# Bidirectional state-space block with feed-forward layer, then softmax attention per image

A Trainium2 kernel in raw Bass, and a series of changes to it. Each change is traced through the code, then its result is given.

`layer0` walks 32 tiles of 512 tokens in a skewed pipeline: iteration k runs the `OWN` steps of tile k, the `NEXT` steps of tile k+1 and the `BACK` steps of tile k-1 over 48 ticks. PE, ACT, Pool and the vector engine read the same tick tables in their own programs, and SP moves tiles between HBM and SBUF. PSUM is divided into three front banks, two back banks and three decay banks, reused in job order. Semaphore counts such as `front_full`, `front_out`, `back_full` and `back_dve`, computed from a step's place in the tables, and `dec_full`, computed from the pair and its tick, order sharing between engines. `layer1` then runs attention per image over the stored keys, queries and values, with values and probabilities held as a high and a low part, and adds the scaled result to the stored residual.

## The inputs

The reference program's inputs, by name, type and shape:

~~~text
x: float32 [4, 64, 64, 256]
L0_conv_norm_g: float32 [256]
L0_conv_norm_b: float32 [256]
L0_conv_in_proj_W: float32 [256, 768]
L0_conv_fwd_xproj_W: float32 [384, 64]
L0_conv_fwd_dt_W: float32 [48, 384]
L0_conv_fwd_dt_b: float32 [384]
L0_conv_fwd_A_log: float32 [384, 8]
L0_conv_fwd_D: float32 [384]
L0_conv_bwd_xproj_W: float32 [384, 64]
L0_conv_bwd_dt_W: float32 [48, 384]
L0_conv_bwd_dt_b: float32 [384]
L0_conv_bwd_A_log: float32 [384, 8]
L0_conv_bwd_D: float32 [384]
L0_conv_dw_kernel: float32 [3, 3, 1, 384]
L0_conv_pw_W: float32 [384, 384]
L0_conv_gate: float32 [384]
L0_conv_out_W: float32 [384, 256]
L0_conv_norm2_g: float32 [256]
L0_conv_norm2_b: float32 [256]
L0_conv_fuse_W1: float32 [256, 512]
L0_conv_fuse_b1: float32 [512]
L0_conv_fuse_W2: float32 [512, 256]
L0_conv_fuse_b2: float32 [256]
L1_conv_Wf: float32 [256, 32]
L1_conv_bf: float32 [32]
L1_conv_Wg: float32 [256, 32]
L1_conv_bg: float32 [32]
L1_conv_Wh: float32 [256, 256]
L1_conv_bh: float32 [256]
L1_conv_Wo: float32 [256, 256]
L1_conv_bo: float32 [256]
L1_conv_gamma: float32 [1]
~~~

## The kernel

This version passes the check below. Parts that the changes do not touch are left out, as marked.

~~~python
from contextlib import ExitStack
import concourse.bass as bass
from concourse import mybir
ALU = mybir.AluOpType
ACT = mybir.ActivationFunctionType
AX = mybir.AxisListType
F32 = mybir.dt.float32
F32R = mybir.dt.float32r
P = 128
B, H, W, C = 4, 64, 64, 256
INNER = 384
STATES = 8
RANK = 48
CK = C // 8
EPS = 1e-5
KB = C // P
CB = INNER // P
TOK = 512
TILES = B * H * W // TOK
PER_IMAGE = H * W // TOK
ROWS = TOK // W
T = 4
SPLIT = 3 * CK
TICKS = 48
OWN = {
    0: ["dtb0"], 1: ["dtb1"], 2: ["dtb2"], 3: ["z0"], 4: ["z1"], 5: ["z2"],
    8: ["conv0a"], 9: ["conv0b"], 11: ["conv0c"], 12: ["utb0", "utb1"], 13: ["utb2", "utb3"],
    14: ["conv1a"], 15: ["conv1b"], 17: ["conv1c"], 20: ["conv2a"], 21: ["conv2b"], 22: ["conv2c"],
    26: ["pw0"], 28: ["pw1"], 30: ["pw2"],
}
NEXT = {
    8: ["ln1_stats"], 9: ["ln1_mean"], 12: ["ln1_std"], 14: ["ln1_rstd"], 15: ["ln1_shift"], 16: ["ln1_norm"],
    19: ["xnt0", "xnt1", "xnth"], 23: ["proj"], 24: ["bct"], 25: ["gd_mul"], 26: ["gd_sum"],
    31: ["inx0"], 32: ["inx1"], 33: ["inx2", "inx3"], 34: ["inx4"], 35: ["inx5"],
    36: ["dtf0"], 37: ["dtf1"], 38: ["dtf2"], 42: ["utf0"], 43: ["utf1"], 44: ["utf2"], 45: ["utf3"],
}
BACK = {
    0: ["yt0"], 1: ["yt1"], 2: ["yt2"], 6: ["out0"], 7: ["out1"], 10: ["ln2_stats"], 11: ["ln2_mean"],
    12: ["ln2_std"], 13: ["ln2_rstd"], 14: ["ln2_shift"], 15: ["ln2_norm"], 16: ["h2t0"], 18: ["h2t1"],
    24: ["w10"], 25: ["w11"], 27: ["w12"], 29: ["w13"], 34: ["w20"], 37: ["w21"],
    39: ["x1t0"], 40: ["x1t1"], 42: ["fg0"], 44: ["v0"], 46: ["v1"],
}
DECAYS_AT = [0, 6, 12, 18, 24, 31, 36, 42]
def steps_in_order(*tables):
    return [s for tick in range(TICKS) for table in tables for s in table.get(tick, [])]
NOT_PSUM = ("ln1", "ln2", "gd")
def psum_jobs(*tables):
    return [s.removesuffix("c") for s in steps_in_order(*tables)
            if not s.startswith(NOT_PSUM) and not (s.startswith("conv") and s[-1] in "ab")]
NEXT_JOBS, OWN_JOBS, FRONT_JOBS = psum_jobs(NEXT), psum_jobs(OWN), psum_jobs(OWN, NEXT)
BACK_JOBS = psum_jobs(BACK)
FRONT_BANKS, BACK_BANKS, DECAY_BANKS = 3, 2, 3
BY_DVE = ("yt", "out", "w2", "v")
SPLIT_JOBS = 3
PAIR_OPS = [["p1a"], ["p1b", "s1a"], ["s1b", "p2a", "y1a"], ["p2b", "s2a", "y1b"], ["p3a", "s2b", "y2a"],
            ["p3b", "y3a", "y2b", "y3b"]]
PAIR_LIST = [op for tick in PAIR_OPS for op in tick]
PAIRS = STATES // 2
FIRST_OPS = 2
DIR_OPS = PAIRS * len(PAIR_LIST) + FIRST_OPS
TILE_OPS = 2 * DIR_OPS
FILLS = 6
def exact(k):
    return isinstance(k, int)
def iteration_of(tile, step):
    return tile - 1 if step in NEXT_JOBS else tile
def jobs_of(it):
    if exact(it) and it == -1:
        return NEXT_JOBS
    return OWN_JOBS if exact(it) and it == TILES - 1 else FRONT_JOBS
def jobs_before(it):
    return 0 if exact(it) and it == -1 else len(FRONT_JOBS) * it + len(NEXT_JOBS)
def front_job(tile, step):
    it = iteration_of(tile, step)
    return jobs_before(it) + jobs_of(it).index(step) + 1
def front_bank(tile, step):
    return jobs_of(iteration_of(tile, step)).index(step) % FRONT_BANKS
def bank_user_before(tile, step):
    it = iteration_of(tile, step)
    at = jobs_of(it).index(step)
    if at >= FRONT_BANKS:
        return jobs_before(it) + at - FRONT_BANKS + 1, jobs_of(it)[at - FRONT_BANKS]
    if exact(it) and it == -1:
        return None, None
    jobs = jobs_of(it - 1) if exact(it) else FRONT_JOBS
    last = max(j for j in range(len(jobs)) if j % FRONT_BANKS == at)
    return jobs_before(it) - len(jobs) + last + 1, jobs[last]
def back_job(g, step):
    return len(BACK_JOBS) * g + BACK_JOBS.index(step) + 1
def emptied(g, step):
    dve = step.startswith(BY_DVE)
    same = [s for s in BACK_JOBS if s.startswith(BY_DVE) == dve]
    return dve, len(same) * g + same.index(step) + 1
def state_op(k, d, pair, op):
    at = PAIR_LIST.index(op) + 1
    if pair > 0:
        at += FIRST_OPS
    else:
        at += (PAIR_LIST.index(op) >= 1) + (PAIR_LIST.index(op) >= 3)
    return TILE_OPS * k + DIR_OPS * d + pair * len(PAIR_LIST) + at
def token_of(d, j):
    return j if d == 0 else T - 1 - j
def layer0(nc, keep, x, w, f_d, g_d, v_d, xres_d):
    ctx = ExitStack()
    with ctx:
        def sb(name, shape, dt=F32):
            return ctx.enter_context(nc.sbuf_tensor(name, shape, dt))
        def sem(name):
            return ctx.enter_context(nc.semaphore(name))
# ... lines 110 to 136 left out
        eps = sb("eps", [P, 1])
        edge = sb("edge", [P, 2 * TILES])
        b2_bc = sb("b2_bc", [P, C])
        res_bc = keep["res_bc"]
# ... lines 141 to 162 left out
        conv_sb = y_ch
        xb = sb("xb", [P, T, C])
        stats2 = sb("stats2", [P, T, 6])
        mv2 = sb("mv2", [P, T, 2])
# ... lines 167 to 175 left out
        psF = [ctx.enter_context(nc.psum_tensor(f"psF{i}", [P, 512], F32)) for i in range(FRONT_BANKS)]
        psB = [ctx.enter_context(nc.psum_tensor(f"psB{i}", [P, 512], F32)) for i in range(BACK_BANKS)]
        psD = [ctx.enter_context(nc.psum_tensor(f"psD{i}", [P, 512], F32)) for i in range(DECAY_BANKS)]
        prepare(nc, w, locals())
        x_tok = x.rearrange("b (j wr dr) (wc dc) c -> (b j) dr dc wr wc c", wr=ROWS // 2, dr=2, dc=2)
        x_row = x.rearrange("b h w c -> (b h) w c")
        x_loaded = sem("x_loaded")
# ... lines 183 to 196 left out
        y_half = sem("y_half")
        xb_loaded = sem("xb_loaded")
        stats2_ok = sem("stats2_ok")
        std2_ok = sem("std2_ok")
        bias2_ok = sem("bias2_ok")
        back_full = sem("back_full")
        back_dve = sem("back_dve")
        back_act = sem("back_act")
        fg_high = sem("fg_high")
        fg_ok = sem("fg_ok")
        v_high = sem("v_high")
        fg_stored = sem("fg_stored")
        v_stored = sem("v_stored")
        res_stored = sem("res_stored")
        apart = sem("apart")
        def ticks(k, part):
            for tick in range(TICKS):
                todo = []
                if part in ("all", "tail", "noback"):
                    todo += [(s, k, "own") for s in OWN.get(tick, [])]
                if part in ("all", "front", "noback"):
                    todo += [(s, k + 1, "next") for s in NEXT.get(tick, [])]
                if part in ("all", "tail", "back"):
                    todo += [(s, k - 1, "back") for s in BACK.get(tick, [])]
                yield tick, todo
        def iterations(eng, body, after=2):
            body(-1, 1, "front")
            body(0, 0, "noback")
            body(1, 1, "all")
            with eng.Fori(0, (TILES - 2 - after) // 2) as j:
                body(2 * j + 2, 0, "all")
                body(2 * j + 3, 1, "all")
            for k in range(TILES - after, TILES - 1):
                body(k, k % 2, "all")
            body(TILES - 1, 1, "tail")
            body(TILES, 0, "back")
        block = ctx.enter_context(nc.Block())
        @block.sync
        def _(sp):
            def load_front(f):
                for t in range(T):
                    sp.dma_start(xf[:, t, :], x_tok[f, t // 2, t % 2]).then_inc(x_loaded, 16)
                above = 0 if exact(f) and f == 0 else ROWS * f - 1
                below = B * H - 1 if exact(f) and f == TILES - 1 else ROWS * f + ROWS
                sp.dma_start(xf[0:W, T, :], x_row[above]).then_inc(x_loaded, 16)
                sp.dma_start(xf[W:P, T, :], x_row[below]).then_inc(x_loaded, 16)
            load_front(0)
            def body(k, par, part):
                g = k - 1
                if part in ("all", "tail", "back"):
                    if not exact(g) or g > 0:
                        sp.wait_ge(res_stored, 16 * g)
                        sp.wait_ge(back_full, back_job(g - 1, "x1t1"))
                    for t in range(T):
                        sp.dma_start(xb[:, t, :], x_tok[g, t // 2, t % 2]).then_inc(xb_loaded, 16)
                if part in ("all", "front", "noback") and not (exact(k) and k + 2 > TILES - 1):
                    sp.wait_ge(front_full, front_job(k + 1, "xnth"))
                    load_front(k + 2)
                if part in ("all", "tail", "back"):
                    sp.wait_ge(back_dve, emptied(g, "w21")[1])
                    sp.dma_start(xres_d[g], xb[:, :, :]).then_inc(res_stored, 16)
                    sp.wait_ge(fg_ok, g + 1)
                    for dst, r0, parts in ((f_d, 0, (fg_hi, fg_hi, fg_lo)), (g_d, CK, (fg_hi, fg_lo, fg_hi))):
                        for i, src in enumerate(parts):
                            sp.dma_start(dst[g, i * CK:(i + 1) * CK, :],
                                         src[r0:r0 + CK, :].bitcast(F32)).then_inc(fg_stored, 16)
                    for i in range(2):
                        sp.wait_ge(back_dve, emptied(g, f"v{i}")[1])
                        sp.dma_start(v_d[g, :, 2 * i:2 * i + 2, :], v_st[:, i, :, :].bitcast(F32)).then_inc(v_stored, 16)
            iterations(sp, body, after=4)
            sp.wait_ge(res_stored, 16 * TILES)
            sp.wait_ge(fg_stored, 96 * TILES)
            sp.wait_ge(v_stored, 32 * TILES)
        @block.tensor
        def _(pe):
            def turn(out, in_):
                return pe.transpose(out, in_, ident[:, :])
            def front(step, f, par):
                if step.startswith(NOT_PSUM):
                    return
                kind, i = (step, "") if step in ("proj", "bct", "xnth") else (step[:-1], step[-1])
                job = step
                if step.startswith("conv"):
                    kind, i = "conv", step[4]
                    job = "conv" + i
                bank = psF[front_bank(f, job)]
                n, user = bank_user_before(f, job)
                if n is not None and not (kind == "conv" and step[-1] != "a"):
                    pe.wait_ge(front_out, n)
                    if user.startswith("xnt"):
                        pe.wait_ge(split_ok, SPLIT_JOBS * (iteration_of(f, job) + 2))
                if kind == "xnt":
                    if i == "0":
                        pe.wait_ge(stats1_ok, 5 * f + 5)
                    for t in range(T):
                        mm = turn(bank[:, t * P:(t + 1) * P], xf[:, t, int(i) * P:int(i) * P + P])
                elif kind == "xnth":
                    for kb in range(KB):
                        mm = turn(bank[:, kb * P:(kb + 1) * P], xf[:, T, kb * P:(kb + 1) * P])
                elif kind in ("inx", "z", "proj"):
                    if kind == "inx":
                        cb, dr = int(i) // 2, int(i) % 2
                        outs, src = bank[:, 0:TOK // 2 + W], [x[:, :, dr, :] for x in xnt]
                        wts = [x[:, :, cb * P:(cb + 1) * P] for x in in_w]
                    else:
                        outs = bank[:, :].rearrange("p (h n) -> p h n", h=2)
                        src = [x[:, :, :, 0:TOK // 2] for x in xnt]
                        c0 = INNER + int(i or 0) * P
                        wts = xproj_w if kind == "proj" else [x[:, :, c0:c0 + P] for x in in_w]
                    if kind == "proj":
                        pe.wait_ge(split_ok, SPLIT_JOBS * (f + 1))
                    for n, (a, b) in enumerate(((0, 0), (0, 1), (1, 0))):
                        for kb in range(KB):
                            mm = pe.matmul(outs, wts[a][:, kb, :], src[b][:, kb],
                                           start=n == 0 and kb == 0, stop=n == 2 and kb == KB - 1)
                elif kind == "bct":
                    pe.wait_ge(front_out, front_job(f, "proj"))
                    for t in range(T):
                        mm = turn(bank[:, t * P:(t + 1) * P], proj_sb[:, t * P:(t + 1) * P])
# ... lines 316 to 345 left out
                mm.then_inc(front_full, 1)
            def back(step, g, par):
                if step.startswith(NOT_PSUM):
                    return
# ... lines 350 to 352 left out
                if at >= BACK_BANKS:
                    dve, n = emptied(g, BACK_JOBS[at - BACK_BANKS])
                    pe.wait_ge(back_dve if dve else back_act, n)
                elif not (exact(g) and g == 0):
                    last = max(j for j in range(len(BACK_JOBS)) if j % BACK_BANKS == at % BACK_BANKS)
                    dve, n = emptied(g - 1, BACK_JOBS[last])
                    pe.wait_ge(back_dve if dve else back_act, n)
# ... lines 360 to 364 left out
                elif kind == "out":
                    if i == 0:
                        pe.wait_ge(back_dve, emptied(g, "yt2")[1])
                    for t in range(2):
                        for cb in range(CB):
# ... lines 370 to 377 left out
                elif kind == "w1":
                    if i == 0:
                        pe.wait_ge(back_act, emptied(g, "h2t1")[1])
                    for kb in range(KB):
                        mm = pe.matmul(bank[:, :], w1[:, kb, i * P:(i + 1) * P], xt[:, kb, :],
                                       start=kb == 0, stop=kb == KB - 1)
                elif kind == "w2":
                    if i == 0:
                        pe.wait_ge(back_act, emptied(g, "w13")[1])
                    for t in range(2):
                        for fb in range(2 * KB):
# ... lines 389 to 391 left out
                elif kind == "x1t":
                    if i == 0:
                        pe.wait_ge(back_dve, emptied(g, "w21")[1])
                    for t in range(T):
                        mm = turn(bank[:, t * P:(t + 1) * P], xb[:, t, i * P:(i + 1) * P])
                elif kind == "fg":
                    if i == 0:
                        pe.wait_ge(back_act, emptied(g, "x1t1")[1])
                    for kb in range(KB):
                        mm = pe.matmul(bank[0:2 * CK, :], fg_w[:, kb, :], xt[:, kb, :],
                                       start=kb == 0, stop=kb == KB - 1)
                elif kind == "v":
                    for t in range(2):
                        for kb in range(KB):
                            t4 = 2 * i + t
                            mm = pe.matmul(bank[:, t * C:(t + 1) * C], xt[:, kb, t4 * P:(t4 + 1) * P],
                                           value_w[:, kb, :], start=kb == 0, stop=kb == KB - 1)
                mm.then_inc(back_full, 1)
            def turn_decays(k, par, pair8, j):
                d, pair, n = pair8 // PAIRS, pair8 % PAIRS, j % 2
# ... lines 412 to 425 left out
                mm.then_inc(dec_full, 1)
            def body(k, par, part):
                for tick, todo in ticks(k, part):
                    if part not in ("front", "back"):
                        turn_decays(k, par, tick // 6, tick % 6)
                    for step, tile, where in todo:
                        if where == "back":
                            back(step, tile, 1 - par)
                        else:
                            front(step, tile, 1 - par if where == "next" else par)
            iterations(pe, body)
        @block.scalar
        def _(act):
            def front(step, f, par):
# ... lines 440 to 503 left out
                last.then_inc(front_out, 1)
            def back(step, g, par):
                if step == "ln2_std":
                    act.wait_ge(stats2_ok, 5 * g + 2)
                    nc.scalar.activation(std2[:, :, :], mv2[:, :, 1:2], ACT.Sqrt, bias=eps[:, :]).then_inc(std2_ok, 1)
                    return
                if step.startswith(NOT_PSUM) or step.startswith(("yt", "out", "w2")):
                    return
                bank = psB[BACK_JOBS.index(step) % BACK_BANKS]
                i = int(step[-1])
                act.wait_ge(back_full, back_job(g, step))
                if step.startswith("h2t"):
                    nc.scalar.activation(xt[:, i, :], bank[:, :], ACT.Identity, scale=col[:, g2_c[i]:g2_c[i] + 1],
                                         bias=col[:, b2_c[i]:b2_c[i] + 1]).then_inc(back_act, 1)
                elif step.startswith("w1"):
                    nc.scalar.activation(hid[:, i, :], bank[:, :], ACT.Gelu,
                                         bias=col[:, fb1_c[i]:fb1_c[i] + 1]).then_inc(back_act, 1)
                elif step.startswith("x1t"):
                    nc.scalar.activation(xt[:, i, :], bank[:, :], ACT.Copy).then_inc(back_act, 1)
                elif step == "fg0":
                    if not (exact(g) and g == 0):
                        act.wait_ge(fg_stored, 96 * g)
                    nc.scalar.activation(fg_raw[0:2 * CK, :], bank[0:2 * CK, :], ACT.Identity,
                                         bias=fg_bias[0:2 * CK, :]).then_inc(back_act, 1)
                    act.wait_ge(back_act, emptied(g, step)[1])
                    nc.scalar.activation(fg_hi[0:2 * CK, :], fg_raw[0:2 * CK, :], ACT.Copy).then_inc(fg_high, 1)
                elif step.startswith("v"):
                    if i == 0 and not (exact(g) and g == 0):
                        act.wait_ge(v_stored, 32 * g)
                    nc.scalar.activation(v_st[:, i, :, 0:C], bank[:, :].rearrange("p (t c) -> p t c", t=2),
                                         ACT.Copy).then_inc(v_high, 1)
            def decays(k, pair8):
# ... lines 536 to 542 left out
                for n in range(2):
                    for cb in range(CB):
                        nc.scalar.activation(dec[:, pair8 % 2, n, cb, :, :],
                                             dt[:, d, cb, first * P:(first + 3) * P].rearrange("p (t w) -> p t w", t=3),
                                             ACT.Exp, scale=decay[:, cb, d, 2 * pair + n:2 * pair + n + 1]
                                             ).then_inc(dec_ok, 1)
            def body(k, par, part):
                for tick, todo in ticks(k, part):
                    if tick in DECAYS_AT and part != "back":
                        slot = DECAYS_AT.index(tick)
                        if slot == 2 * PAIRS - 1 if part == "front" else part != "tail" or slot < 2 * PAIRS - 1:
                            decays(k, slot + 1)
                    for step, tile, where in todo:
                        if where == "back":
                            back(step, tile, 1 - par)
                        else:
                            front(step, tile, 1 - par if where == "next" else par)
            iterations(act, body)
        @block.gpsimd
        def _(pool):
            def multiply(f, step):
# ... lines 564 to 567 left out
                elif not (exact(f) and f == 0):
                    pool.wait_ge(front_full, front_job(f - 1, "utb3"))
                if d == 0 and cb == 0:
                    pool.wait_ge(front_out, front_job(f, "inx5"))
                for dr in range(2):
                    src = xp[:, cb, 1 + dr:dr + ROWS:2, 1:W + 1].rearrange("p wr (wc dc) -> p dc wr wc", dc=2)
# ... lines 574 to 578 left out
                last.then_inc(u_mul, 1)
            def body(k, par, part):
                for tick, todo in ticks(k, part):
                    for step, tile, where in todo:
                        if step.startswith("dt"):
                            multiply(tile, step)
                        elif step == "ln2_norm":
                            pool.wait_ge(stats2_ok, 5 * tile + 5)
                            for t in range(T):
                                last = nc.gpsimd.tensor_tensor(xb[:, t, :], xb[:, t, :], b2_bc[:, :], ALU.add)
                            last.then_inc(bias2_ok, 1)
            iterations(pool, body)
        @block.vector
        def _(dve):
            def norm_step(what, tile, x_in, out, n, stats, mv, std, shift, ok, std_ok):
                base = 5 * tile
                if what == "stats":
# ... lines 596 to 602 left out
                elif what == "rstd":
                    dve.wait_ge(std_ok, tile + 1)
                    last = nc.vector.reciprocal(std[:, :, :], std[:, :, :])
                elif what == "shift":
# ... lines 607 to 615 left out
            def front(step, f, par):
                if step.startswith("ln1") and step != "ln1_std":
                    if step == "ln1_stats":
                        dve.wait_ge(x_loaded, 96 * (f + 1))
                        if not (exact(f) and f == 0):
                            dve.wait_ge(front_out, front_job(f - 1, "inx5"))
                        for s in range(2):
                            last = nc.vector.tensor_scalar(halo_bias[:, s, :], in_bias[:, 0:CB],
# ... lines 624 to 636 left out
                elif step == "gd_mul":
                    dve.wait_ge(front_out, front_job(f, "bct"))
                    nc.vector.tensor_tensor(bcm[:, par, :, :, :], bc[:, par, 0:T:T - 1, :, 0:STATES],
                                            bc[:, par, 0:T:T - 1, :, STATES:2 * STATES], ALU.mult).then_inc(direct_ok, 1)
                elif step == "gd_sum":
                    dve.wait_ge(direct_ok, 2 * f + 1)
                    nc.vector.tensor_reduce(direct[:, par, :, :, :], bcm[:, par, :, :, :], AX.X,
                                            ALU.add).then_inc(direct_ok, 1)
                elif step.startswith("pw"):
# ... lines 646 to 648 left out
                    nc.vector.scalar_tensor_tensor(r_sb[:, cb, :], gel[:, cb % 2, :], mix[:, 1, cb:cb + 1],
                                                   r_sb[:, cb, :], ALU.mult, ALU.add).then_inc(r_ok, 1)
            def back(step, g, par):
                if step.startswith("ln2"):
                    if step != "ln2_std":
                        if step == "ln2_stats":
                            dve.wait_ge(back_dve, emptied(g, "out1")[1])
                        norm_step(step[4:], g, xb, h2, T, stats2, mv2, std2, shift2, stats2_ok, std2_ok)
                    return
                if not step.startswith(("yt", "out", "w2", "v", "fg")):
                    return
                bank = psB[BACK_JOBS.index(step) % BACK_BANKS]
                i = int(step[-1])
                if step == "fg0":
                    dve.wait_ge(fg_high, g + 1)
                    nc.vector.tensor_tensor(fg_lo[0:2 * CK, :], fg_raw[0:2 * CK, :], fg_hi[0:2 * CK, :].bitcast(F32),
                                            ALU.subtract).then_inc(fg_ok, 1)
                    return
                if step.startswith("v"):
                    dve.wait_ge(v_high, 2 * g + i + 1)
                    nc.vector.tensor_tensor(v_st[:, i, :, C:2 * C], bank[:, :].rearrange("p (t c) -> p t c", t=2),
                                            v_st[:, i, :, 0:C].bitcast(F32), ALU.subtract).then_inc(back_dve, 1)
                    return
                dve.wait_ge(back_full, back_job(g, step))
                if step.startswith("yt"):
                    if i == 0:
                        dve.wait_ge(r_ok, CB * g + CB)
                    nc.vector.scalar_tensor_tensor(y_ch[:, i, :], bank[:, :], mix[:, 0, i:i + 1], r_sb[:, i, :],
                                                   ALU.mult, ALU.add).then_inc(y_half, 1)
                    dve.wait_ge(y_half, CB * g + i + 1)
                    nc.vector.tensor_tensor(y_ch[:, i, :], y_ch[:, i, :], q_sb[:, i, :],
                                            ALU.mult).then_inc(back_dve, 1)
                else:
                    half = xb[:, 2 * i:2 * i + 2, :].rearrange("p t c -> p (t c)")
                    if step == "out0":
                        dve.wait_ge(xb_loaded, 16 * T * (g + 1))
                    elif step == "w20":
                        dve.wait_ge(bias2_ok, g + 1)
                    nc.vector.tensor_tensor(half, bank[:, :], half, ALU.add).then_inc(back_dve, 1)
            def states(k, par, pair8, j):
                d, pair = pair8 // PAIRS, pair8 % PAIRS
                def scalar(step, n, what):
                    at = 2 * pair + n + (STATES if what == "c" else 0)
                    return bc[:, par, token_of(d, step), d, at:at + 1]
                def done(op):
                    dve.wait_ge(state_ok, state_op(k, d, pair, op))
# ... lines 695 to 701 left out
                def direct_term(j2):
                    t = token_of(d, 3 * j2)
                    coef = direct[:, par, t // 3, d, :]
                    if d == 0:
                        nc.vector.tensor_scalar(y_tok[:, par, t, :], u[:, d, t, :], coef, None,
                                                ALU.mult).then_inc(state_ok, 1)
                    else:
                        nc.vector.scalar_tensor_tensor(y_tok[:, par, t, :], u[:, d, t, :], coef, y_tok[:, par, t, :],
                                                       ALU.mult, ALU.add).then_inc(state_ok, 1)
                for op in PAIR_OPS[j]:
                    step, n = int(op[1]), "ab".index(op[2])
                    p_t, s_t = p_st[:, n, :], s_st[:, n, :]
                    if op[0] == "p":
                        fill = FILLS * (2 * PAIRS * k + pair8) + j + 1
                        if pair == 0 and op == "p1a":
                            dve.wait_ge(front_out, front_job(k, f"ut{'fb'[d]}3"))
                            if d == 0:
                                dve.wait_ge(direct_ok, 2 * k + 2)
                                if not (exact(k) and k < 2):
                                    dve.wait_ge(back_full, back_job(k - 2, "yt2"))
                        if step > 1:
                            done(f"s{step - 1}{op[2]}")
                        elif pair8 > 0:
                            b8 = pair8 - 1
                            dve.wait_ge(state_ok, state_op(k, b8 // PAIRS, b8 % PAIRS, f"y3{op[2]}"))
                        elif not (exact(k) and k == 0):
                            dve.wait_ge(state_ok, state_op(k - 1, 1, PAIRS - 1, f"y3{op[2]}"))
                        dve.wait_ge(dec_full, fill)
                        dec_ps = psD[j % DECAY_BANKS][:, 0:INNER]
                        if step == 1:
                            nc.vector.scalar_tensor_tensor(p_t, u[:, d, token_of(d, 0), :], scalar(0, n, "b"), dec_ps,
                                                           ALU.mult, ALU.mult).then_inc(state_ok, 1)
                        else:
                            nc.vector.tensor_tensor(p_t, s_t, dec_ps, ALU.mult).then_inc(state_ok, 1)
                    elif op[0] == "s":
                        done(f"p{step}{op[2]}" if step == 1 else f"y1{op[2]}")
                        nc.vector.scalar_tensor_tensor(s_t, u[:, d, token_of(d, step), :], scalar(step, n, "b"), p_t,
                                                       ALU.mult, ALU.add).then_inc(state_ok, 1)
                    else:
                        y_t = y_tok[:, par, token_of(d, step), :]
                        src = s_t if step < 3 else p_t
                        done(f"s{step}{op[2]}" if step < 3 else f"p3{op[2]}")
                        if op[2] == "a" and pair == 0 and d == 0 and step < 3:
                            nc.vector.tensor_scalar(y_t, src, scalar(step, n, "c"), None, ALU.mult).then_inc(state_ok, 1)
                        else:
                            y_before(op)
                            nc.vector.scalar_tensor_tensor(y_t, src, scalar(step, n, "c"), y_t,
                                                           ALU.mult, ALU.add).then_inc(state_ok, 1)
                    if pair == 0 and op == "p1a":
                        if d == 1:
                            dve.wait_ge(state_ok, state_op(k, 0, PAIRS - 1, "y3b"))
                        direct_term(0)
                    if pair == 0 and op == "s1a":
                        direct_term(1)
            def body(k, par, part):
                for tick, todo in ticks(k, part):
                    if part not in ("front", "back"):
                        states(k, par, tick // 6, tick % 6)
                    for step, tile, where in todo:
                        if where == "back":
                            back(step, tile, 1 - par)
                        else:
                            front(step, tile, 1 - par if where == "next" else par)
            iterations(dve, body)
def prepare(nc, w, m):
    ctx = ExitStack()
    with ctx:
        def sem(name):
            return ctx.enter_context(nc.semaphore(name))
        wh, wo, wh_t = (m["hid"][:, i, :].rearrange("p (b c) -> p b c", b=KB) for i in range(3))
        bh_rep = m["hid"][:, 3, 0:KB * P].rearrange("p (b c) -> p b c", b=KB)
        bo_bc = m["hid"][:, 3, KB * P:KB * P + C]
        a_log = m["y_ch"][:, 0, 0:CB * 2 * STATES].rearrange("p (cb d n) -> p cb d n", cb=CB, d=2)
        in_raw = m["r_sb"][:, :, :].rearrange("p cb n -> p (cb n)").rearrange("p (kb n) -> p kb n", kb=KB)
        in_g = m["q_sb"][:, :, :].rearrange("p cb n -> p (cb n)").rearrange("p (kb n) -> p kb n", kb=KB)
        in_gt = m["ut"][:, :, 0:KB * P]
        xproj_raw = m["xt"][:, 0, 0:CB * P].rearrange("p (cb n) -> p cb n", cb=CB)
        xproj_g = m["xt"][:, 1, 0:KB * P].rearrange("p (kb n) -> p kb n", kb=KB)
        col, mix = m["col"], m["mix"]
        ident, ones = m["ident"], m["ones"]
        ps, psB, psD = m["psF"], m["psB"], m["psD"]
        loaded = sem("loaded")
        built = sem("built")
        act_ok = sem("act_ok")
        dve_ok = sem("dve_ok")
        pe_ok = sem("pe_ok")
        split_done, split_done_dve = sem("split_done"), sem("split_done_dve")
        def channels(v):
            return v.rearrange("(b p) -> p b", p=P)
        def rows(v):
            return v.rearrange("(b p) n -> p b n", p=P)
        loads = [
            (in_raw, rows(w["in_proj_W"])),
            (m["pw_w"][:, :, :], rows(w["pw_W"])), (m["out_w"][:, :, :], rows(w["out_W"])),
            (m["w1"][:, :, :], rows(w["fuse_W1"])), (m["w2"][:, :, :], rows(w["fuse_W2"])),
# ... lines 797 to 802 left out
        for i, (weight, bias) in enumerate((("Wf", "bf"), ("Wg", "bg"))):
            loads.append((m["fg_w"][:, :, i * CK:(i + 1) * CK], rows(w[weight])))
            loads.append((m["fg_bias"][i * CK:(i + 1) * CK, 0:1], w[bias].rearrange("(p o) -> p o", o=1)))
        vectors = []
        for c, v in ((m["g1_c"], w["norm_g"]), (m["b1_c"], w["norm_b"]), (m["g2_c"], w["norm2_g"]),
                     (m["b2_c"], w["norm2_b"]), (m["dtb_c"][0], w["fwd_dt_b"]), (m["dtb_c"][1], w["bwd_dt_b"]),
                     (m["df_c"], w["fwd_D"]), (m["db_c"], w["bwd_D"]), (m["gate_c"], w["gate"]),
                     (m["fb1_c"], w["fuse_b1"]), (m["bh_c"], w["bh"])):
            vectors.append((col[:, c[0]:c[-1] + 1], channels(v)))
        for d, v in enumerate((w["fwd_A_log"], w["bwd_A_log"])):
            loads.append((a_log[:, :, d, :], rows(v)))
        dw = w["dw_kernel"].rearrange("kh kw o (cb p) -> cb p (kh kw o)", p=P)
        for cb in range(CB):
            vectors.append((m["taps"][:, cb, :], dw[cb]))
        n_loads = len(loads) + len(vectors)
        with nc.Block() as block:
            @block.sync
# ... lines 820 to 826 left out
            def _(pool):
# ... lines 828 to 833 left out
                nc.gpsimd.affine_select(out=ident[:, :], in_=ident[:, :], compare_op=ALU.not_equal, fill=1.0,
                                        base=0, pattern=[[-1, P]], channel_multiplier=1).then_inc(built, 1)
                nc.gpsimd.memset(m["edge"][:, 0:2 * TILES:2 * PER_IMAGE], 0.0)
                nc.gpsimd.memset(m["edge"][:, 2 * PER_IMAGE - 1:2 * TILES:2 * PER_IMAGE], 0.0).then_inc(built, 1)
            @block.scalar
            def _(act):
# ... lines 840 to 928 left out
KEYS = PER_IMAGE * T
QT = TOK // P
MAX_STEPS = 28
MAX_AT = {}
for _r in range(KEYS):
    MAX_AT.setdefault(_r * MAX_STEPS // KEYS, []).append(_r)
MAX_REDUCE, MAX_DIAGONAL, MAX_SPREAD, MAX_ROWS = MAX_STEPS, MAX_STEPS + 1, MAX_STEPS + 2, MAX_STEPS + 3
def layer1(nc, keep, f_d, g_d, v_d, xres_d, out):
    ctx = ExitStack()
    with ctx:
        def sb(name, shape, dt=F32):
            return ctx.enter_context(nc.sbuf_tensor(name, shape, dt))
        def ps(name):
            return ctx.enter_context(nc.psum_tensor(name, [P, 512], F32))
        def sem(name):
            return ctx.enter_context(nc.semaphore(name))
# ... lines 945 to 982 left out
        def chunks(eng, body):
            with eng.Fori(0, B) as img:
                with eng.Fori(0, PER_IMAGE // 2) as h:
                    body(PER_IMAGE * img + 2 * h, 0, img, PER_IMAGE // 2 * img + h)
                    body(PER_IMAGE * img + 2 * h + 1, 1, img, PER_IMAGE // 2 * img + h)
        block = ctx.enter_context(nc.Block())
        @block.gpsimd
        def _(pool):
            for i, (part, value) in enumerate((
# ... lines 992 to 994 left out
                if i:
                    pool.wait_ge(const_ok, i)
                nc.gpsimd.memset(part, value).then_inc(const_ok, 1)
            def body(c, par, img, half):
                pool.wait_ge(res_loaded[par], 16 * (half + 1))
                for qt in range(QT):
                    last = nc.gpsimd.tensor_tensor(res[:, par, qt, :], res[:, par, qt, :], keep["res_bc"][:, :], ALU.add)
                last.then_inc(res_ok, 1)
            chunks(pool, body)
        @block.sync
        def _(sp):
            def load_keys_max(img):
                sp.dma_start(f_max[0:SPLIT, :, :].bitcast(F32),
                             f_d[bass.ds(img * PER_IMAGE, PER_IMAGE)].rearrange("j r n -> r j n")
                             ).then_inc(fmax_loaded, 16)
            def load_keys_values(img, j):
                sp.dma_start(f_st[0:SPLIT, j, :].bitcast(F32), f_d[img * PER_IMAGE + j]).then_inc(kv_loaded[j], 16)
                for part, dst in ((slice(0, C), vh[:, T * j:T * j + T, 0:C]), (slice(C, 2 * C), vl[:, T * j:T * j + T, :])):
                    sp.dma_start(dst.bitcast(F32), v_d[img * PER_IMAGE + j, :, :, part]).then_inc(kv_loaded[j], 16)
            def load_queries(c, par):
                sp.dma_start(gq[par][0:SPLIT, :].bitcast(F32), g_d[c]).then_inc(g_loaded, 16)
            def load_res(c, par):
                sp.dma_start(res[:, par, :, :], xres_d[c]).then_inc(res_loaded[par], 16)
            def store(c, par):
                for t in range(T):
                    sp.dma_start(out_tok[c, t // 2, t % 2], res[:, par, t, :]).then_inc(out_stored, 16)
# ... lines 1021 to 1070 left out
            def spread_max(c):
                pe.wait_ge(max_ok, 4 * c + 2)
                for qt in range(QT):
                    mm = pe.matmul(ps_m[0][:, qt * P:(qt + 1) * P], ones[:, :], diag[:, qt, :], start=True, stop=True)
                mm.then_inc(bcast_ok, 1)
# ... lines 1076 to 1100 left out
            def body(c, par, img, half):
                scores(c, par, img, 0)
                scores(c, par, img, 1)
                for m in range(KEYS):
                    values_high(c, m)
                    if m + 2 < KEYS:
                        scores(c, par, img, m + 2)
                    for r in MAX_AT.get(m, []):
                        scores_max(c + 1, 1 - par, r)
                    if m == MAX_SPREAD:
                        spread_max(c + 1)
                    values_low(c, m)
# ... lines 1113 to 1119 left out
        def _(act):
            act.sem_inc(exp_ok, 4)
            def body(c, par, img, half):
                for m in range(KEYS):
                    act.wait_ge(s_full, KEYS * c + m + 1)
                    act.wait_ge(pl_ok, KEYS * c + m + 1)
                    nc.scalar.activation(probs[:, m % 3, :], ps_s[m % 2][:, :], ACT.Exp).then_inc(exp_ok, 1)
                    act.wait_ge(pv_ok, KEYS * c + m + 1)
                    nc.scalar.activation(ph[:, m % 3, :], ps_s[m % 2][:, :], ACT.Exp).then_inc(exp_ok, 1)
            chunks(act, body)
        @block.vector
        def _(dve):
            def reduce_max(c, r):
                dve.wait_ge(max_full, KEYS * c + r + 1)
                qt, kc = r // PER_IMAGE, r % PER_IMAGE
                nc.vector.tensor_reduce(part_max[:, qt, kc:kc + 1], ps_m[r % 2][:, :], AX.X, ALU.max).then_inc(max_out, 1)
# ... lines 1136 to 1152 left out
            def low(c, m):
                dve.wait_ge(exp_ok, 2 * KEYS * c + 2 * m + 2 + 4)
                dve.wait_ge(pv_ok, KEYS * c + m + 1)
                nc.vector.tensor_tensor(pl[:, m % 3, :], probs[:, m % 3, :], ph[:, m % 3, :].bitcast(F32),
                                        ALU.subtract).then_inc(pl_ok, 1)
            def body(c, par, img, half):
                for m in range(KEYS):
                    low(c, m)
                    for r in MAX_AT.get(m, []):
                        reduce_max(c + 1, r)
                    if m == MAX_REDUCE:
                        finish_max(c + 1, 0, 1 - par)
                    if m == MAX_DIAGONAL:
                        finish_max(c + 1, 1, 1 - par)
                    if m == MAX_ROWS:
                        finish_max(c + 1, 2, 1 - par)
                        finish_max(c + 1, 3, 1 - par)
                dve.wait_ge(pv_ok, KEYS * (c + 1) + 3)
                for qt in range(QT):
                    last = nc.vector.reciprocal(total[:, qt, :], ps_o[qt][:, C:C + 1])
                last.then_inc(total_ok, 1)
                dve.wait_ge(total_ok, 2 * c + 1)
                nc.vector.tensor_scalar(total[:, :, 0], total[:, :, 0], gamma_sb[:, 0:1], None,
                                        ALU.mult).then_inc(total_ok, 1)
                dve.wait_ge(total_ok, 2 * c + 2)
                dve.wait_ge(res_ok, c + 1)
                for qt in range(QT):
                    nc.vector.scalar_tensor_tensor(res[:, par, qt, :], ps_o[qt][:, 0:C], total[:, qt, :],
                                                   res[:, par, qt, :], ALU.mult, ALU.add).then_inc(o_out, 1)
# ... lines 1182 to 1190 left out
def exact_zero(v):
    return isinstance(v, int) and v == 0
def build(nc, x, w, out):
    f_d = nc.dram_tensor("keys_d", [TILES, SPLIT, TOK], F32, kind="Internal").ap()
    g_d = nc.dram_tensor("queries_d", [TILES, SPLIT, TOK], F32, kind="Internal").ap()
    v_d = nc.dram_tensor("values_d", [TILES, P, T, 2 * C], F32, kind="Internal").ap()
    xres_d = nc.dram_tensor("residual_d", [TILES, P, T, C], F32, kind="Internal").ap()
    with ExitStack() as ctx:
        keep = {
            "ident": ctx.enter_context(nc.sbuf_tensor("ident", [P, P], F32)),
            "ones": ctx.enter_context(nc.sbuf_tensor("ones", [P, P], F32)),
            "gamma": ctx.enter_context(nc.sbuf_tensor("gamma_sb", [P, 1], F32)),
            "res_bc": ctx.enter_context(nc.sbuf_tensor("res_bc", [P, C], F32)),
# ... lines 1204 to 1210 left out
def kernel(**inputs):
# ... lines 1212 to 1218 left out
    for short, name in names.items():
        a = _np.ascontiguousarray(inputs[name])
        arrays[f"in_{name}_dram"] = a
        args[short] = nc.dram_tensor(f"in_{name}_dram", a.shape, _mybir.dt.from_np(a.dtype), kind="ExternalInput").ap()
    out = nc.dram_tensor("out_0_dram", (B, H, W, C), F32, kind="ExternalOutput").ap()
# ... lines 1224 to 1227 left out
~~~

## The check

Each version is built for the chip and then run in the instruction-level simulator with its race detector on. The run must end, and the outputs must be finite and agree with the reference within bounds. A version can fail by a data race (a PSUM bank conflict among them), a semaphore race, a deadlock, NaN or inf, wrong values, a read of memory that it has not written, or a refusal by the build. The simulator fills memory that was never written with NaN and refuses most reads of bytes that still belong to an earlier tile.

## Change 1, to the kernel above

~~~diff
--- before.py
+++ after.py
@@ -49,6 +49,7 @@
             if not s.startswith(NOT_PSUM) and not (s.startswith("conv") and s[-1] in "ab")]
 NEXT_JOBS, OWN_JOBS, FRONT_JOBS = psum_jobs(NEXT), psum_jobs(OWN), psum_jobs(OWN, NEXT)
 BACK_JOBS = psum_jobs(BACK)
+LAG = 1
 FRONT_BANKS, BACK_BANKS, DECAY_BANKS = 3, 2, 3
 BY_DVE = ("yt", "out", "w2", "v")
 SPLIT_JOBS = 3
@@ -240,15 +241,13 @@
                 below = B * H - 1 if exact(f) and f == TILES - 1 else ROWS * f + ROWS
                 sp.dma_start(xf[0:W, T, :], x_row[above]).then_inc(x_loaded, 16)
                 sp.dma_start(xf[W:P, T, :], x_row[below]).then_inc(x_loaded, 16)
+            def load_back(g):
+                for t in range(T):
+                    sp.dma_start(xb[:, t, :], x_tok[g, t // 2, t % 2]).then_inc(xb_loaded, 16)
             load_front(0)
+            load_back(0)
             def body(k, par, part):
                 g = k - 1
-                if part in ("all", "tail", "back"):
-                    if not exact(g) or g > 0:
-                        sp.wait_ge(res_stored, 16 * g)
-                        sp.wait_ge(back_full, back_job(g - 1, "x1t1"))
-                    for t in range(T):
-                        sp.dma_start(xb[:, t, :], x_tok[g, t // 2, t % 2]).then_inc(xb_loaded, 16)
                 if part in ("all", "front", "noback") and not (exact(k) and k + 2 > TILES - 1):
                     sp.wait_ge(front_full, front_job(k + 1, "xnth"))
                     load_front(k + 2)
@@ -260,6 +259,10 @@
                         for i, src in enumerate(parts):
                             sp.dma_start(dst[g, i * CK:(i + 1) * CK, :],
                                          src[r0:r0 + CK, :].bitcast(F32)).then_inc(fg_stored, 16)
+                    if not exact(g) or g < TILES - 1:
+                        sp.wait_ge(res_stored, 16 * (g + 1))
+                        sp.wait_ge(back_full, back_job(g, "x1t1"))
+                        load_back(g + 1)
                     for i in range(2):
                         sp.wait_ge(back_dve, emptied(g, f"v{i}")[1])
                         sp.dma_start(v_d[g, :, 2 * i:2 * i + 2, :], v_st[:, i, :, :].bitcast(F32)).then_inc(v_stored, 16)
@@ -754,10 +757,15 @@
                     if pair == 0 and op == "s1a":
                         direct_term(1)
             def body(k, par, part):
+                late = []
                 for tick, todo in ticks(k, part):
                     if part not in ("front", "back"):
                         states(k, par, tick // 6, tick % 6)
-                    for step, tile, where in todo:
+                    late.append(todo)
+                    due = [late.pop(0)] if len(late) > LAG else []
+                    if tick == TICKS - 1:
+                        due += late
+                    for step, tile, where in sum(due, []):
                         if where == "back":
                             back(step, tile, 1 - par)
                         else:
~~~

The change loads `xb` for the first tile up front and each later tile after the previous tile's residual store, and runs the vector engine's scheduled steps one tick late. Two things are to be checked: whether every access to `xb` for one tile finishes before `load_back` overwrites it, and whether the delayed steps signal before PE or ACT blocks the decays that `states` awaits through `dec_full`.

For tile g the vector engine's `out0`, `out1`, `w20` and `w21` and Pool's `b2_bc` add change `xb`; the `ln2` steps, PE's `x1t` transposes and SP's store read it. Pool waits `stats2_ok` at 5g+5, and `w20` waits `bias2_ok`. The store waits `emptied(g, "w21")`, 9g+7 of `back_dve`. `load_back(g + 1)` then waits `res_stored` at 16(g+1) and `back_full` at 18g+15, which is `x1t1`; the Trainium skill's page "TensorE: Matmul & The Clock Gate" has matmuls complete in program order, so `x1t0` is done too. Every access precedes the overwrite.

A vector step of tick s now runs after `states` of tick s+1. That needs `turn_decays` of tick s+1, which PE issues before its own steps of that tick, so a PE wait one tick later can be met. The gaps include `yt0` 0 to `yt2` 2, `yt2` 2 to `out0` 6, `ln1_norm` 16 to `xnt0` 19, `w21` 37 to `x1t0` 39 and, at a single tick, `ln2_norm` 15 to `h2t0` 16. On ACT, `ln2_std` (12) waits for `ln2_mean` (11), which needs pair 2, whose decays ACT issued at tick 6. Tick 47 empties `late`. No circle forms.

Verdict: it passes the check.

Result: the version passed the check.

## Change 2, on top of change 1

~~~diff
--- before.py
+++ after.py
@@ -23,22 +23,22 @@
 SPLIT = 3 * CK
 TICKS = 48
 OWN = {
-    0: ["dtb0"], 1: ["dtb1"], 2: ["dtb2"], 3: ["z0"], 4: ["z1"], 5: ["z2"],
-    8: ["conv0a"], 9: ["conv0b"], 11: ["conv0c"], 12: ["utb0", "utb1"], 13: ["utb2", "utb3"],
-    14: ["conv1a"], 15: ["conv1b"], 17: ["conv1c"], 20: ["conv2a"], 21: ["conv2b"], 22: ["conv2c"],
-    26: ["pw0"], 28: ["pw1"], 30: ["pw2"],
+    0: ["dtb0"], 1: ["dtb1"], 2: ["dtb2"], 4: ["z0"], 5: ["z1"], 6: ["z2"],
+    9: ["conv0a"], 10: ["conv0b"], 11: ["conv0c"], 12: ["utb0", "utb1"], 13: ["utb2", "utb3"],
+    14: ["conv1a"], 15: ["conv1b"], 16: ["conv1c"], 18: ["conv2a"], 19: ["conv2b"], 20: ["conv2c"],
+    25: ["pw0"], 27: ["pw1"], 29: ["pw2"],
 }
 NEXT = {
-    8: ["ln1_stats"], 9: ["ln1_mean"], 12: ["ln1_std"], 14: ["ln1_rstd"], 15: ["ln1_shift"], 16: ["ln1_norm"],
-    19: ["xnt0", "xnt1", "xnth"], 23: ["proj"], 24: ["bct"], 25: ["gd_mul"], 26: ["gd_sum"],
-    31: ["inx0"], 32: ["inx1"], 33: ["inx2", "inx3"], 34: ["inx4"], 35: ["inx5"],
+    9: ["ln1_stats"], 10: ["ln1_mean"], 12: ["ln1_std"], 14: ["ln1_rstd"], 16: ["ln1_shift"], 17: ["ln1_norm"],
+    21: ["xnt0"], 22: ["xnt1"], 23: ["xnth"], 26: ["proj"], 28: ["bct"], 29: ["gd_mul"], 31: ["gd_sum"],
+    30: ["inx0"], 31: ["inx1"], 32: ["inx2"], 33: ["inx3"], 34: ["inx4"], 35: ["inx5"],
     36: ["dtf0"], 37: ["dtf1"], 38: ["dtf2"], 42: ["utf0"], 43: ["utf1"], 44: ["utf2"], 45: ["utf3"],
 }
 BACK = {
-    0: ["yt0"], 1: ["yt1"], 2: ["yt2"], 6: ["out0"], 7: ["out1"], 10: ["ln2_stats"], 11: ["ln2_mean"],
-    12: ["ln2_std"], 13: ["ln2_rstd"], 14: ["ln2_shift"], 15: ["ln2_norm"], 16: ["h2t0"], 18: ["h2t1"],
-    24: ["w10"], 25: ["w11"], 27: ["w12"], 29: ["w13"], 34: ["w20"], 37: ["w21"],
-    39: ["x1t0"], 40: ["x1t1"], 42: ["fg0"], 44: ["v0"], 46: ["v1"],
+    1: ["yt0"], 2: ["yt1"], 3: ["yt2"], 7: ["out0"], 8: ["out1"], 10: ["ln2_stats"], 11: ["ln2_mean"],
+    12: ["ln2_std"], 13: ["ln2_rstd"], 14: ["ln2_shift"], 15: ["ln2_norm"], 17: ["h2t0"], 18: ["h2t1"],
+    22: ["w10"], 23: ["w11"], 24: ["w12"], 26: ["w13"], 32: ["w20"], 34: ["w21"],
+    38: ["x1t0"], 39: ["x1t1"], 41: ["fg0"], 43: ["v0"], 45: ["v1"],
 }
 DECAYS_AT = [0, 6, 12, 18, 24, 31, 36, 42]
 def steps_in_order(*tables):
~~~

The change rewrites the tick tables `OWN`, `NEXT` and `BACK`, spreading several grouped steps over separate ticks, with the one-tick lag kept. Two things are to be checked: whether the `back_dve` counts PE waits for can be reached under the lag without stalling `turn_decays`, and whether `NEXT` as evaluated contains every step, so that `direct_ok` reaches the count `states` awaits.

With the lag of the version it starts from, a vector step of tick s runs after `states` of tick s+1, whose `turn_decays` PE issues before its own steps of tick s+1. PE's `back_dve` waits lie further on: `yt2` (3) needs `yt0` (1), `out0` (7) needs `yt2` (3), `h2t0` (17) needs `out0` (7), `x1t0` (38) needs `w21` (34). These counts can be reached and `turn_decays` is not stalled by them.

`NEXT` holds `31: ["gd_sum"]` and, one line on, `31: ["inx1"]`. A Python dictionary keeps the last value of a repeated key, so `gd_sum` is in no tick. The two steps `gd_mul` and `gd_sum` each add 1 to `direct_ok`. In `body(-1, 1, "front")` only `gd_mul` of the two runs, so the count is 1. In `body(0, 0, "noback")`, `states` at op `p1a` meets `dve.wait_ge(direct_ok, 2 * k + 2)`, which asks for 2. The next increment is tile 1's `gd_mul`, listed at tick 29 of this same body, behind the wait in the vector engine's own program. The engine waits for itself, and the run deadlocks. `direct` is also left without its sum, but `direct_term` stands after the wait.

Verdict: it deadlocks.

Result: the version deadlocked.

~~~text
DeadlockException: Deadlock detected!
simulate(): machine quiescent with 17 timeline(s) still parked — deadlock:
  Core 0: DVE waits for an instruction of its own.
  The program has branches, so an instruction said to be still to come may never run.
  Core 0: DVE is stuck at I-6277 (EventSemaphore, just before kernel.py:735): direct_ok (Sem115) is 1 and must be >= 2. DVE I-6543 (Tenso
~~~

## Change 3, to the kernel above

~~~diff
--- before.py
+++ after.py
@@ -23,15 +23,14 @@
 SPLIT = 3 * CK
 TICKS = 48
 OWN = {
-    0: ["dtb0"], 1: ["dtb1"], 2: ["dtb2"], 3: ["z0"], 4: ["z1"], 5: ["z2"],
-    8: ["conv0a"], 9: ["conv0b"], 11: ["conv0c"], 12: ["utb0", "utb1"], 13: ["utb2", "utb3"],
-    14: ["conv1a"], 15: ["conv1b"], 17: ["conv1c"], 20: ["conv2a"], 21: ["conv2b"], 22: ["conv2c"],
-    26: ["pw0"], 28: ["pw1"], 30: ["pw2"],
+    0: ["dtb0"], 1: ["dtb1"], 2: ["dtb2"], 5: ["z0"], 6: ["z1"], 8: ["z2", "conv0a"], 10: ["conv0b"],
+    11: ["conv0c"], 12: ["utb0"], 13: ["conv1a"], 14: ["utb1"], 15: ["conv1b"], 16: ["utb2"], 17: ["conv1c"],
+    18: ["utb3"], 19: ["conv2a"], 20: ["conv2b"], 21: ["conv2c"], 27: ["pw0"], 29: ["pw1"], 30: ["pw2"],
 }
 NEXT = {
-    8: ["ln1_stats"], 9: ["ln1_mean"], 12: ["ln1_std"], 14: ["ln1_rstd"], 15: ["ln1_shift"], 16: ["ln1_norm"],
-    19: ["xnt0", "xnt1", "xnth"], 23: ["proj"], 24: ["bct"], 25: ["gd_mul"], 26: ["gd_sum"],
-    31: ["inx0"], 32: ["inx1"], 33: ["inx2", "inx3"], 34: ["inx4"], 35: ["inx5"],
+    10: ["ln1_stats"], 11: ["ln1_mean"], 14: ["ln1_std"], 15: ["ln1_rstd"], 16: ["ln1_shift"],
+    17: ["ln1_norm"], 21: ["xnt0"], 22: ["xnt1"], 23: ["xnth"], 26: ["proj"], 28: ["bct"],
+    29: ["gd_mul", "inx0"], 31: ["inx1", "gd_sum"], 32: ["inx2"], 33: ["inx3"], 34: ["inx4"], 35: ["inx5"],
     36: ["dtf0"], 37: ["dtf1"], 38: ["dtf2"], 42: ["utf0"], 43: ["utf1"], 44: ["utf2"], 45: ["utf3"],
 }
 BACK = {
~~~

The change interleaves the `utb` steps with the `conv1` steps and retimes the `z`, `ln1`, `xnt`, `proj`, `gd` and `inx` steps. Two things are to be checked: whether the `psF` bank of `conv1` is used by no other job from `conv1a` until its result is read, and whether PE and ACT advance `front_full` and `front_out` in the order `FRONT_JOBS` gives.

In the new `FRONT_JOBS`, counted from 0, `utb0` is 7, `utb1` 8, `utb2` 9, `conv1` 10, `utb3` 11, `conv2` 12 and `xnt0` 13. With three banks `conv1` takes bank 1. Between `conv1a` (13) and `conv1c` (17) PE also runs `utb1` (14) in bank 2 and `utb2` (16) in bank 0. Each `psF` tensor is 512 fp32, one 2 KiB bank, and the Trainium skill's page "PSUM — Partial Sum Buffer" limits the clearing of `has_written` to the bank written. `conv1a` waits `front_out` for `utb0`, the earlier user; the next, `xnt0` at tick 21, waits for `conv1`. The bank belongs to `conv1` throughout.

`psum_jobs` reads the tables tick by tick, `OWN` before `NEXT`, and `ticks` hands PE and ACT the same order. `conv1` is counted once, at `conv1c`, after `utb2` and before `utb3`; at tick 21 `conv2c` precedes `xnt0`, and at tick 29 `pw1` precedes `inx0`. The counts rise in list order. No key of `NEXT` repeats, so `gd_mul` (29) and `gd_sum` (31) both run and give `direct_ok` its two counts per tile.

Verdict: it passes the check.

Result: the version passed the check.

## Change 4, on top of change 3

~~~diff
--- before.py
+++ after.py
@@ -23,14 +23,15 @@
 SPLIT = 3 * CK
 TICKS = 48
 OWN = {
-    0: ["dtb0"], 1: ["dtb1"], 2: ["dtb2"], 5: ["z0"], 6: ["z1"], 8: ["z2", "conv0a"], 10: ["conv0b"],
-    11: ["conv0c"], 12: ["utb0"], 13: ["conv1a"], 14: ["utb1"], 15: ["conv1b"], 16: ["utb2"], 17: ["conv1c"],
-    18: ["utb3"], 19: ["conv2a"], 20: ["conv2b"], 21: ["conv2c"], 27: ["pw0"], 29: ["pw1"], 30: ["pw2"],
+    0: ["dtb0"], 1: ["dtb1"], 2: ["dtb2"], 4: ["z0"], 5: ["z1"], 6: ["z2"],
+    9: ["conv0a"], 10: ["conv0b"], 11: ["conv0c"], 12: ["utb0", "utb1"], 13: ["utb2", "utb3"],
+    14: ["conv1a"], 15: ["conv1b"], 16: ["conv1c"], 18: ["conv2a"], 19: ["conv2b"], 20: ["conv2c"],
+    25: ["pw0"], 27: ["pw1"], 29: ["pw2"],
 }
 NEXT = {
-    10: ["ln1_stats"], 11: ["ln1_mean"], 14: ["ln1_std"], 15: ["ln1_rstd"], 16: ["ln1_shift"],
-    17: ["ln1_norm"], 21: ["xnt0"], 22: ["xnt1"], 23: ["xnth"], 26: ["proj"], 28: ["bct"],
-    29: ["gd_mul", "inx0"], 31: ["inx1", "gd_sum"], 32: ["inx2"], 33: ["inx3"], 34: ["inx4"], 35: ["inx5"],
+    9: ["ln1_stats"], 10: ["ln1_mean"], 12: ["ln1_std"], 14: ["ln1_rstd"], 16: ["ln1_shift"], 17: ["ln1_norm"],
+    21: ["xnt0"], 22: ["xnt1"], 23: ["xnth"], 26: ["proj"], 28: ["bct"], 29: ["gd_mul"], 31: ["gd_sum"],
+    30: ["inx0"], 31: ["inx1"], 32: ["inx2"], 33: ["inx3"], 34: ["inx4"], 35: ["inx5"],
     36: ["dtf0"], 37: ["dtf1"], 38: ["dtf2"], 42: ["utf0"], 43: ["utf1"], 44: ["utf2"], 45: ["utf3"],
 }
 BACK = {
~~~

The change groups the `utb` steps in pairs ahead of `conv1a` again and gives most `z`, `conv`, `pw` and `ln1` steps and `inx0` new ticks. Two things are to be checked: whether the evaluated `NEXT` dictionary schedules every step that adds to `direct_ok`, and whether each `psF` bank is released through `front_out` and `split_ok` before its next user under the new `FRONT_JOBS`.

`NEXT` lists `31: ["gd_sum"]` at the end of one line and `31: ["inx1"]` on the next. When Python builds the dictionary the second value replaces the first, so no tick holds `gd_sum`. Per tile `direct_ok` should rise by 2, once from `gd_mul` and once from `gd_sum`. Of these two, `body(-1, 1, "front")` runs only `gd_mul` for tile 0, leaving 1. At tick 0 of `body(0, 0, "noback")`, `states` reaches `p1a` with `pair == 0` and `d == 0` and waits `direct_ok` at 2·0+2 = 2. The following increment, `gd_mul` for tile 1, is at tick 29 of that body, later in the same vector program. The wait stands in front of every step that could satisfy it.

For the banks, `FRONT_JOBS` still has 34 jobs, since `psum_jobs` ignores `gd` steps. `xnt0`, `xnt1` and `xnth` are 13, 14 and 15; `pw0` (16), `proj` (17) and `pw1` (18) take their banks 1, 2 and 0, and each waits `front_out` and `split_ok` at 3(k+2). The three `conv` groups run at ticks 9–11, 14–16 and 18–20 with no other front job among them. The banks are released in order; the vector engine's wait on itself is the deadlock.

Verdict: it deadlocks.

Result: the version deadlocked.

~~~text
DeadlockException: Deadlock detected!
simulate(): machine quiescent with 17 timeline(s) still parked — deadlock:
  Core 0: DVE waits for an instruction of its own.
  The program has branches, so an instruction said to be still to come may never run.
  Core 0: DVE is stuck at I-6273 (EventSemaphore, just before kernel.py:732): direct_ok (Sem115) is 1 and must be >= 2. DVE I-6536 (Tenso
~~~
